# Four-layer graph network: edge networks, weighted products and node sums

A Trainium2 kernel in raw Bass, and a series of changes to it. Each change is traced through the code, then its result is given.

The kernel runs four layers over 6250 nodes and 100000 edges, writing edge rows to DRAM in destination and source order. In each layer PE transposes edge rows into PSUM bank 0 and ACT copies them to SBUF. PE then runs the small edge network's first layer through bank 1, ACT applies its activation, and PE's summed messages are added by DVE to per-tile sums in SBUF. Beside this, SP loads source-order payloads in 49 rounds of four slots into the ring `pay_s`, and Pool scatters each slot to `rows_s`; `payload_in[s]` and `sent[s]` order the two. `stage` drains the calling engine, adds one to `stage_end` and waits for all five engines.

## The inputs

The reference program's inputs, by name, type and shape:

~~~text
x: float32 [6250, 160]
src: int32 [100000]
dst: int32 [100000]
edge_attr_10: float32 [100000, 10]
edge_attr_16: float32 [100000, 16]
edge_attr_3: float32 [100000, 3]
edge_attr_4: float32 [100000, 4]
edge_attr_64: float32 [100000, 64]
edge_attr_8: float32 [100000, 8]
node_vec1: float32 [6250, 1]
node_vec1_n2: float32 [6250, 1]
node_vec1_n3: float32 [6250, 1]
L0_gnn_Wfc1: float32 [16, 64]
L0_gnn_Wfc2: float32 [64, 192]
L0_gnn_Wsc0: float32 [64, 64]
L0_gnn_Wsc1: float32 [32, 32]
L0_gnn_Wl1_0: float32 [64, 64]
L0_gnn_Wl1_1: float32 [32, 32]
L0_gnn_Wl2_s: float32 [96, 64]
L0_gnn_Wl2_v: float32 [96, 32]
L0_gnn_Wa: float32 [96, 1]
L1_gnn_Ws_sc_a: float32 [64, 64]
L1_gnn_Wv_sc_a: float32 [32, 32]
L1_gnn_Ws_sc_c: float32 [64, 64]
L1_gnn_Wv_sc_c: float32 [32, 32]
L1_gnn_Ws_l1_a: float32 [64, 64]
L1_gnn_Wv_l1_a: float32 [32, 32]
L1_gnn_Ws_l1_c: float32 [64, 64]
L1_gnn_Wv_l1_c: float32 [32, 32]
L1_gnn_W_fc1: float32 [10, 100]
L1_gnn_W_fc2: float32 [100, 192]
L1_gnn_Ws_l2_a: float32 [96, 96]
L1_gnn_Wv_l2_a: float32 [96, 96]
L1_gnn_Ws_l2_c: float32 [96, 96]
L1_gnn_Wv_l2_c: float32 [96, 96]
L1_gnn_Ws_l3: float32 [96, 64]
L1_gnn_Wv_l3: float32 [96, 32]
L2_gnn_W_skip0: float32 [64, 96]
L2_gnn_W_skip1: float32 [32, 32]
L2_gnn_W_nl0: float32 [64, 64]
L2_gnn_W_nl1: float32 [32, 32]
L2_gnn_W_fc1: float32 [64, 64]
L2_gnn_W_fc2: float32 [64, 224]
L2_gnn_W_out_s: float32 [96, 96]
L2_gnn_W_out_v: float32 [128, 32]
L3_gnn_Wsc0: float32 [64, 64]
L3_gnn_Wsc1: float32 [32, 32]
L3_gnn_Wl1_0: float32 [64, 64]
L3_gnn_Wl1_1: float32 [32, 32]
L3_gnn_Wfc1: float32 [8, 64]
L3_gnn_Wfc2: float32 [64, 64]
L3_gnn_Wfc3: float32 [64, 192]
L3_gnn_Wl2_s: float32 [96, 64]
L3_gnn_Wl2_v: float32 [96, 32]
L3_gnn_Wa: float32 [96, 1]
~~~

## The kernel

This version passes the check below. Parts that the changes do not touch are left out, as marked.

~~~python
from contextlib import ExitStack
import concourse.bass as bass
from concourse import mybir
ALU = mybir.AluOpType
ACT = mybir.ActivationFunctionType
F32 = mybir.dt.float32
I32 = mybir.dt.int32
I16 = mybir.dt.int16
AX_X = mybir.AxisListType.X
N, E, D = 6250, 100000, 160
S, V = 64, 32
P = 128
NT = -(-N // P)
NREST = N - (NT - 1) * P
EM = 780
EC = EM + 4
REST = P * EM
NLAST = E - REST - P
PAIRS = -(-((E + NT * 255) // 256) // 8) * 8
QUADS = PAIRS // 2
ITERS = PAIRS // 8
SLOTS = (QUADS + 3) * 512
CC = 30
CHUNKS = EM // CC
ES = (CHUNKS + 1) * CC
OFF_BUCKET = 64 * P
HC = 4
RING = 4
ROUNDS = EC // (RING * HC)
IN_EDGES, IN_POST, IN_GAP, IN_PRE = (13, 13), (4, 5), (1, 1), (8, 4)
assert sum(IN_EDGES + IN_POST + IN_GAP + IN_PRE) == ROUNDS
PURE = 20
TILES_PER_FILL = (NT - 1) // (CHUNKS - PURE)
SLOT_OPS = 11
ROW_D = dict(w=40, a16=0, a10=16, a8=26, sh=34, dl=38, idx=39)
ROW_S = dict(w=71, a64=0, sh=64, dl=69, idx=70)
LAYERS = [
# ... lines 38 to 43 left out
PAIR_STEP = ROW_D["w"]
PAIR_ROWS = PAIR_STEP + ROW_D["sh"]
NC_IDENT, NC_TRI, NC_IOTA, NC_ONES, NC_BUCKET, NC_STEP = 0, 128, 256, 384, 512, 512 + NT
STEPC = -(-PAIRS // P)
NCONST = NC_STEP + STEPC
def shape_constants():
    import numpy as np
    c = np.zeros((P, NCONST), np.float32)
    c[:, NC_IDENT:NC_IDENT + P] = np.eye(P)
    c[:, NC_TRI:NC_TRI + P] = np.triu(np.ones((P, P)), 1)
    c[:, NC_IOTA:NC_IOTA + P] = np.arange(1, P + 1)
    c[:, NC_ONES:NC_ONES + P] = 1.0
    c[:, NC_BUCKET:NC_BUCKET + NT] = np.arange(NT)
    c[:, NC_STEP:] = np.arange(STEPC)[None, :] * P + np.arange(P)[:, None]
    return c
def gnn_kernel(nc, A, out):
    with ExitStack() as ctx:
        sem = lambda name: ctx.enter_context(nc.semaphore(name))
        rows_d = nc.dram_tensor("rows_by_dst", (SLOTS, ROW_D["w"]), F32).ap()
        rows_s = nc.dram_tensor("rows_by_src", (SLOTS, ROW_S["w"]), F32).ap()
        table = nc.dram_tensor("node_table", (NT * P, D), F32).ap()
        skip_dram = nc.dram_tensor("node_skip", (NT * P, 192), F32).ap()
        bucket_dram = nc.dram_tensor("bucket_of_pair", (2, STEPC * P), I16).ap()
        TOTAL = 51900
        arena = ctx.enter_context(nc.sbuf_tensor("arena", [P, TOTAL], F32))
# ... lines 69 to 122 left out
        PAY_W = ROW_S["w"] + 1
        keep = EC * 8 + RING * HC * PAY_W
        top[0] = TOTAL - keep
        KEPT = top[0]
        tail = cut(EC, 8)
        pay_s = [cut(HC, PAY_W) for _ in range(RING)]
        B = []
        for L, c in enumerate(LAYERS):
# ... lines 131 to 154 left out
            else:
                b["E0"] = [cut(4, D) for _ in range(2)]
            b["tT"] = [cut(4 if L == 2 else 2, P) for _ in range(2)]
            b["hT"] = [cut(4 if L == 1 else 2, P) for _ in range(2)]
            if L == 3:
                b["h1T"] = [cut(2, P) for _ in range(2)]
            rings_end = top[0]
            top[0] = rings
# ... lines 163 to 175 left out
            if L in (0, 1, 3):
                top[0] = max(top[0], rings + 8000)
            b["ws"] = cut(2, 640) if L != 2 else None
            top[0] = max(top[0], rings_end)
            assert L > 1 or top[0] <= KEPT
            if L == 0:
# ... lines 182 to 191 left out
        bank = ctx.enter_context(nc.psum_tensor("bank", [P, 8, 512], F32))
        onehot_p = bank[:, 2:5, :].rearrange("p a b -> p (a b)")[:, 0:NT * (CC + 1)].rearrange("p (k c) -> p k c", c=CC + 1)
        bucket_p = bank[:, 5, 0:NT]
        f_bank = lambda L, s: 6 + s if L == 0 else 4 + 2 * s
        def w_bank(s):
            return bank[:, 2 + 2 * s:4 + 2 * s, :].rearrange("p g (v w) -> p v g w", v=2)
        def turn_bank(u, n=1):
            return bank[:, 0, P * u:P * (u + n)]
        def hidden_bank(u, n=1):
            return bank[:, 1, P * u:P * (u + n)]
        def hidden2_bank(u, n=1):
            return bank[:, 0, 256 + P * u:256 + P * (u + n)]
        stage_end, front_end = sem("stage_end"), sem("front_end")
        const_in = sem("const_in")
        idx_in, idx_s_in, off_set, zero_set = sem("idx_in"), sem("idx_s_in"), sem("off_set"), sem("zero_set")
        x_in = sem("x_in")
        weights_in = sem("weights_in")
        prefilled_d, prefilled_s = sem("prefilled_d"), sem("prefilled_s")
        dve_step, act_step = sem("dve_step"), sem("act_step")
        totals_done, offsets_done = sem("totals_done"), sem("offsets_done")
        slot_step = [sem(f"slot_step{i}") for i in range(2)]
# ... lines 213 to 219 left out
        stats_ready = sem("stats_ready")
        payload_in = [sem(f"payload_in{i}") for i in range(RING)]
        sent = [sem(f"sent{i}") for i in range(RING)]
        scattered = [sem(f"scattered{i}") for i in range(2)]
        rest_scattered = sem("rest_scattered")
# ... lines 225 to 228 left out
        prod_free = sem("prod_free")
        turned, turned_sb, hidden1, hidden1_sb, hidden2, hidden_sb = (
            sem(n) for n in ("turned", "turned_sb", "hidden1", "hidden1_sb", "hidden2", "hidden_sb"))
        e_scaled, dot_step = sem("e_scaled"), sem("dot_step")
        w_ready, first_products, copies_done, x_ready = sem("w_ready"), sem("first_products"), sem("copies_done"), sem("x_ready")
# ... lines 234 to 237 left out
        table_out = [sem(f"table_out{i}") for i in range(2)]
        agg_zero = sem("agg_zero")
        agg_st, agg_T, aggA_sb, aggB_sb, o_ready, o_tmp, o_gate, o_y = (
            sem(n) for n in ("agg_st", "agg_T", "aggA_sb", "aggB_sb", "o_ready", "o_tmp", "o_gate", "o_y"))
# ... lines 242 to 244 left out
        ENGINES = 5
        def stage(e, n):
            e.drain().then_inc(stage_end, 1)
            e.wait_ge(stage_end, ENGINES * n)
        def front(e):
            e.drain().then_inc(front_end, 1)
            e.wait_ge(front_end, 4)
        class Count:
            def __init__(self, s):
                self.s, self.n = s, 0
            def up(self, ins):
                ins.then_inc(self.s, 1)
                self.n += 1
# ... lines 258 to 261 left out
            def spread(dst, w):
                for m in range(3):
                    r.append((dst[m:96:3, 32 * m:32 * m + 32], w))
# ... lines 265 to 319 left out
        loads_to = [16 * sum(n_loads[:L + 1]) for L in range(4)]
        def first_round(L, part):
            at = 0
            for l in range(L + 1):
                for name, n in (("pre", IN_PRE[l - 1] if l else 0), ("edges", IN_EDGES[l] if l < 2 else 0),
                                ("post", IN_POST[l] if l < 2 else 0), ("gap", IN_GAP[l] if l < 2 else 0)):
                    if (l, name) == (L, part):
                        return at
                    at += n
        def stage_of(L, k):
            return 4 * L + k - 1
        tile_at = lambda t: bass.ds(X0 + t * D, D)
        x_tile = lambda t: arena[:, tile_at(t)]
        def agg_tile(L, t):
            return arena[:, bass.ds(B[L]["agg_off"] + t * LAYERS[L]["aw"], LAYERS[L]["aw"])]
        def out_count(upto, s):
            tiles = NT - NT // 2 if s == 0 else NT // 2
            return sum(16 * tiles * (2 if L == 2 else 1) for L in range(upto))
        def rows_base(L, q):
            return L * (ITERS + (1 if q < 2 else 0))
        def gath_base(L, s):
            return L * (ITERS + (1 if s == 0 else 0))
# ... lines 342 to 347 left out
        def arena_col(off, t):
            return arena[:, off + t:off + t + 1] if isinstance(t, int) else arena[:, bass.ds(t + off, 1)]
        @block.sync
        def _(sp):
            sp.dma_start(const, A["consts"]).then_inc(const_in, 16)
            full = (NT - 1) * P
            def load_index(idx, name, landed):
                sp.dma_start(idx[:, 0:EM], A[name][0:REST].rearrange("(p c) -> p c", c=EM)).then_inc(landed, 16)
                with nc.allow_non_contiguous_dma(reason="the last columns, one index per partition"):
                    sp.dma_start(idx[:, EM:EM + 1], A[name][REST:REST + P].rearrange("(p o) -> p o", o=1)).then_inc(landed, 16)
                    sp.dma_start(idx[0:NLAST, EM + 1:EM + 2], A[name][REST + P:E].rearrange("(p o) -> p o", o=1)).then_inc(landed, 16)
# ... lines 359 to 362 left out
            for name, at, w in (("edge_attr_16", ROW_D["a16"], 16), ("edge_attr_10", ROW_D["a10"], 10),
                                ("edge_attr_8", ROW_D["a8"], 8), ("edge_attr_4", ROW_D["sh"], 4)):
                sp.dma_start(pay_rest[:, 0, at:at + w], A[name][REST:REST + P, :]).then_inc(rest_in, 16)
                sp.dma_start(pay_rest[0:NLAST, 1, at:at + w], A[name][REST + P:E, :]).then_inc(rest_in, 16)
            def prefill(rows, w, landed):
                per = SLOTS * w // P
                whole = per // 2048
                flat = rows.rearrange("(p r) w -> p (r w)", p=P)
                for k in range(0, whole):
                    sp.dma_start(flat[:, 2048 * k:2048 * k + 2048], zrow).then_inc(landed, 16)
                if per % 2048:
                    sp.dma_start(flat[:, 2048 * whole:per], zrow[:, 0:per % 2048]).then_inc(landed, 16)
            sp.wait_ge(zero_set, 3)
            prefill(rows_d, ROW_D["w"], prefilled_d)
# ... lines 377 to 382 left out
            for i, name in enumerate(("node_vec1", "node_vec1_n2", "node_vec1_n3")):
                with nc.allow_non_contiguous_dma(reason="node scalars, one per partition"):
                    sp.dma_start(nv[:, i, 0:NT - 1], A[name][0:full, :].rearrange("(t p) o -> p (t o)", p=P)).then_inc(x_in, 16)
                    sp.dma_start(nv[0:NREST, i, NT - 1:NT], A[name][full:N, :]).then_inc(x_in, 16)
            prefill(rows_s, ROW_S["w"], prefilled_s)
            def turn_buckets(o):
                sp.wait_ge(table_done, o + 1)
                with nc.allow_non_contiguous_dma(reason="a short table"):
                    sp.dma_start(bucket_dram[o, :].rearrange("(c p) -> p c", p=P), step_i).then_inc(step_out, 16)
                sp.wait_ge(step_out, 16 * (o + 1))
                sp.dma_start(bucket_rows[o][0:1, :], bucket_dram[o:o + 1, :]).then_inc(step_in, 16)
                sp.wait_ge(step_in, 16 * (o + 1))
            for o in range(2):
                turn_buckets(o)
            def load_payload(r, s):
                if not (isinstance(r, int) and r == 0):
                    sp.wait_ge(sent[s], r * (16 * HC))
                last = isinstance(r, int) and r == ROUNDS - 1 and s == RING - 1
                col = r * (RING * HC) + HC * s
                if last:
                    sp.dma_start(pay_s[s][:, 0, 0:64], A["edge_attr_64"][REST:REST + P, :]).then_inc(payload_in[s], 16)
                    sp.dma_start(pay_s[s][0:NLAST, 1, 0:64], A["edge_attr_64"][REST + P:E, :]).then_inc(payload_in[s], 16)
                else:
                    sp.dma_start(pay_s[s][:, :, 0:64], A["edge_attr_64"][0:REST, :].rearrange("(p c) w -> p c w", c=EM)[:, bass.ds(col, HC), :]
                                 ).then_inc(payload_in[s], 16)
                sp.dma_start(pay_s[s][:, :, 64:PAY_W], tail[:, bass.ds(col, HC), :]).then_inc(payload_in[s], 16)
            def load_round(r):
                for s in range(RING):
                    load_payload(r, s)
            def load_rounds(first, n):
                if n:
                    with sp.Fori(first, first + n) as r:
                        load_round(r)
            for L, c in enumerate(LAYERS):
                b = B[L]
                sp.wait_ge(agg_zero, max(1, 2 * L))
                with nc.allow_non_contiguous_dma(reason="weights"):
                    for dst, srcw in weight_loads(L):
                        sp.dma_start(dst, srcw).then_inc(weights_in, 16)
                if L in (1, 2):
                    load_rounds(first_round(L - 1, "gap") + 1, IN_GAP[L - 1])
                sp.wait_ge(weights_in, loads_to[L])
                if L == 0:
                    front(sp)
                else:
                    stage(sp, stage_of(L, 1))
                def store(t, s, k):
                    sp.wait_ge(u_ready, k + 2)
                    sp.dma_start(table[bass.ds(t * P, P), :], b["u"][s][:, 0:D]).then_inc(table_out[s], 16)
                    if L == 2:
                        sp.dma_start(skip_dram[bass.ds(t * P, P), :], b["u"][s][:, 160:352]).then_inc(table_out[s], 16)
                def stores(first, n):
                    with sp.Fori(first // 2, (first + n) // 2) as i:
                        for s in range(2):
                            store(i * 2 + s, s, i * 2 + (NT * L + s + 1))
                if L in (1, 2):
                    n, r0 = IN_PRE[L - 1], first_round(L, "pre")
                    per = NT // n // 2
                    def stores_and_round(k, r):
                        for j in range(per):
                            for s in range(2):
                                store(k * (2 * per) + (2 * j + s), s, k * (2 * per) + (NT * L + 2 * j + s + 1))
                            if r is not None:
                                for s in range(RING * j // per, RING * (j + 1) // per):
                                    load_payload(r, s)
                    with sp.Fori(0, n - 2) as k:
                        stores_and_round(k, k + r0 + 1)
                    stores_and_round(n - 2, r0 + n - 1)
                    stores_and_round(n - 1, r0 + n if L == 1 else None)
                    if 2 * per * n < NT - 1:
                        stores(2 * per * n, (NT - 1) - 2 * per * n)
                else:
                    stores(0, NT - 1)
                store(NT - 1, 0, NT * L + NT)
                for s in range(2):
                    sp.wait_ge(table_out[s], out_count(L + 1, s))
                if L == 0:
                    sp.wait_ge(prefilled_s, 16 * -(-(SLOTS * ROW_S["w"] // P) // 2048))
                stage(sp, stage_of(L, 2))
                R = rows_s if L == 2 else rows_d
                w = c["rows"]["w"]
                per_quad = R.rearrange("(q p u) w -> p q (u w)", p=P, u=4)
                def load(q, s, k):
                    sp.wait_ge(x_ready, k)
                    sp.wait_ge(copies_done, k)
                    sp.dma_start(b["rows"][s].rearrange("p a b -> p (a b)"), per_quad[:, q, :] if isinstance(q, int) else
                                 per_quad[:, bass.ds(q, 1), :].rearrange("p a b -> p (a b)")).then_inc(rows_in[s], 16)
                def load_iteration(i, r):
                    for s in range(4):
                        load(i * 4 + s, s, i * 4 + ((QUADS + 1) * L + s + 1))
                        if r is not None:
                            load_payload(r, s)
                moving = IN_EDGES[L] if L < 2 else 0
                if moving:
                    load_iteration(0, first_round(L, "edges") if L == 0 else None)
                    with sp.Fori(1, moving) as i:
                        load_iteration(i, i + first_round(L, "edges"))
                with sp.Fori(moving, ITERS) as i:
                    load_iteration(i, None)
                for s in range(3 if L == 3 else 2):
                    load(QUADS + s, s, (QUADS + 1) * L + QUADS + s + 1)
                if L < 2:
                    load_round(first_round(L, "post"))
                stage(sp, stage_of(L, 3))
                if L < 2:
                    load_rounds(first_round(L, "post") + 1, IN_POST[L])
                if L == 2:
                    def fetch(t, s, k):
                        if k is not None:
                            sp.wait_ge(o_y, k)
                        sp.dma_start(b["sk"][s], skip_dram[bass.ds(t * P, P), :]).then_inc(skip_in[s], 16)
                    fetch(0, 0, None)
                    fetch(1, 1, None)
                    with sp.Fori(0, NT // 2 - 1) as i:
                        for s in range(2):
                            fetch(i * 2 + (s + 2), s, i * 2 + (s + 1))
# ... lines 499 to 505 left out
        def _(pool):
# ... lines 507 to 509 left out
            def scatter_rows(i, s):
                pool.wait_ge(payload_ready, i * 2 + (s + 1))
                pool.sem_inc(pool_steps, 1)
                for j in range(CC):
                    pool.indirect_dma_start(
                        out=rows_d, out_offset=bass.IndirectOffsetOnAxis(ap=adr[s][:, j:j + 1], axis=0),
                        in_=pay_d[s][:, j, :], in_offset=None).then_inc(scattered[s], 16)
            def scatter_rest():
                pool.wait_ge(rest_in, 16 * 8)
                pool.sem_inc(pool_steps, 1)
                pool.wait_ge(rest_ready, 1)
                pool.sem_inc(pool_steps, 1)
                for j, n in ((0, P), (1, NLAST)):
                    pool.indirect_dma_start(
                        out=rows_d, out_offset=bass.IndirectOffsetOnAxis(ap=addr_d[0:n, EM + j:EM + j + 1], axis=0),
                        in_=pay_rest[0:n, j, :], in_offset=None).then_inc(rest_scattered, 16)
            def send(s, j, r):
                last = isinstance(r, int) and r == ROUNDS - 1 and s == RING - 1
                if last and j > 1:
                    return
                n = (P, NLAST)[j] if last else P
                if j == 0:
                    pool.wait_ge(payload_in[s], r * 32 + (48 if last else 32))
                    pool.sem_inc(pool_steps, 1)
                w = ROW_S["w"]
                pool.indirect_dma_start(
                    out=rows_s, out_offset=bass.IndirectOffsetOnAxis(ap=pay_s[s].bitcast(I32)[0:n, j, w:w + 1], axis=0),
                    in_=pay_s[s][0:n, j, 0:w], in_offset=None).then_inc(sent[s], 16)
            def send_rounds(first, n):
                whole = n - 1 if first + n == ROUNDS else n
                with pool.Fori(first, first + whole) as r:
                    for s in range(RING):
                        for j in range(HC):
                            send(s, j, r)
                for r in range(first + whole, first + n):
                    for s in range(RING):
                        for j in range(HC):
                            send(s, j, r)
            for L, c in enumerate(LAYERS):
                b = B[L]
                first = [b["w1"], b["w2"]] + ([b["wmid"]] if L == 3 else []) + [b["ws"], b["pv"], b["oa"], b["om"]] + ([b["oc"]] if L == 2 else [])
                for k, v in enumerate(first):
                    ins = pool.memset(v, 0.0)
                    if k == len(first) - 1:
                        ins.then_inc(agg_zero, 1)
                if L == 0:
                    pool.wait_ge(prefilled_d, 16 * -(-(SLOTS * ROW_D["w"] // P) // 2048))
# ... lines 557 to 564 left out
                else:
                    if L < 3:
                        send_rounds(first_round(L - 1, "gap"), IN_GAP[L - 1])
                    stage(pool, stage_of(L, 1))
                    pool.memset(b["agg"], 0.0).then_inc(agg_zero, 1)
                    if L < 3:
                        send_rounds(first_round(L, "pre"), IN_PRE[L - 1])
                    if L == 2:
                        for s in range(RING):
                            pool.wait_ge(sent[s], 16 * HC * ROUNDS - (16 * (HC - 2) if s == RING - 1 else 0))
                stage(pool, stage_of(L, 2))
                def gather(s, k_rows, k_free, r):
# ... lines 577 to 588 left out
                def gather_iteration(i, r):
                    for s in range(4):
                        gather(s, i * 16 + 16 * (rows_base(L, s) + 1), i * 4 + ((QUADS + 1) * L + s + 1), r)
# ... lines 592 to 602 left out
                    def take(t, s, k):
                        pool.wait_ge(agg_T, k)
                        pool.tensor_copy(b["aggS"][s], agg_tile(L, t)).then_inc(agg_st, 1)
# ... lines 606 to 611 left out
        def _(act):
            act.wait_ge(const_in, 16)
            def load_chunk(k, s):
                for name, st in (("edge_attr_16", st16), ("edge_attr_10", st10), ("edge_attr_8", st8), ("edge_attr_4", st4)):
                    w = A[name].shape[1]
                    act.dma_start(st[s].rearrange("p c w -> p (c w)"),
                                  A[name][0:REST, :].rearrange("(p c) w -> p (c w)", c=EM)[:, bass.ds(k * (CC * w), CC * w)]).then_inc(stage_in[s], 16)
            def fill(i, s, more=True):
                k = i * 2 + s
                cols = bass.ds(k * CC, CC)
# ... lines 622 to 646 left out
            for L, c in enumerate(LAYERS):
# ... lines 648 to 665 left out
                def normed(t, s, k):
                    act.wait_ge(hT_ready, k)
                    act.activation(b["h"][s], x_tile(t), ACT.Relu, bias=arena_col(ln_bias_off, t),
                                   scale=arena_col(ln_rstd_off, t)).then_inc(h_ready, 1)
                def second(t, s, k):
                    act.wait_ge(f_ready, k)
                    act.activation(b["utmp"][s], bank[:, f_bank(L, s) + 1, 0:320], ACT.Copy, scale=arena_col(nv_off + NT, t)).then_inc(f_tmp, 1)
                NB = NT * L
                if L == 0:
# ... lines 675 to 678 left out
                    def fill_and_norm(i, more):
                        for s in range(2):
                            fill(i, s, more)
                            for j in range(TILES_PER_FILL):
                                t = (i - PURE // 2) * (2 * TILES_PER_FILL) + (TILES_PER_FILL * s + j)
                                normed(t, j % 2, t + 1)
                    with act.Fori(PURE // 2, CHUNKS // 2 - 1) as i:
                        fill_and_norm(i, True)
                    fill_and_norm(CHUNKS // 2 - 1, False)
                    normed(NT - 1, 0, NT)
                else:
                    normed(0, 0, NB + 1)
                    normed(1, 1, NB + 2)
                    with act.Fori(0, NT // 2 - 1) as i:
                        for s in range(2):
                            normed(i * 2 + (s + 2), s, i * 2 + (NB + s + 3))
# ... lines 695 to 700 left out
                stage(act, stage_of(L, 2))
                def act_turn(par, kt):
                    act.wait_ge(turned, kt)
                    tT = b["tT"][par]
                    if L == 2:
                        act.activation(tT[0:ROW_S["w"], :, :], turn_bank(0, 4)[0:ROW_S["w"], :].rearrange("p (a b) -> p a b", b=P), ACT.Copy).then_inc(turned_sb, 1)
                    else:
                        act.activation(tT[0:PAIR_ROWS, :, :], turn_bank(0, 2)[0:PAIR_ROWS, :].rearrange("p (a b) -> p a b", b=P),
                                       ACT.Copy).then_inc(turned_sb, 1)
                def act_hidden(par, kh):
                    act.wait_ge(hidden1, kh)
                    first = hidden_bank(0, 2).rearrange("p (a b) -> p a b", b=P)
                    if L == 0:
                        act.activation(b["hT"][par], first, ACT.Silu, scale=0.25).then_inc(hidden_sb, 1)
                    elif L == 1:
                        act.activation(b["hT"][par][0:100, :, :], hidden_bank(0, 4)[0:100, :].rearrange("p (a b) -> p a b", b=P), ACT.Silu).then_inc(hidden_sb, 1)
                    elif L == 2:
                        act.activation(b["hT"][par], first, ACT.Relu).then_inc(hidden_sb, 1)
                    else:
                        act.activation(b["h1T"][par], first, ACT.Gelu_apprx_tanh, scale=8.0 ** -0.5).then_inc(hidden1_sb, 1)
                def act_hidden2(par, kh):
                    act.wait_ge(hidden2, kh)
                    act.activation(b["hT"][par], hidden2_bank(0, 2).rearrange("p (a b) -> p a b", b=P), ACT.Gelu_apprx_tanh,
                                   scale=0.125).then_inc(hidden_sb, 1)
                def act_scale(q, i, k_free):
                    s, gs = q % 2, q % 4
                    act.wait_ge(gath_in[gs], i * 64 + 64 * (gath_base(L, gs) + 1 + q // 4))
                    act.wait_ge(prod_free, k_free)
                    sh = c["rows"]["sh"]
                    for u in range(4):
                        G = b["gath"][gs][:, u, :]
                        col = lambda m: b["rows"][gs][:, u, sh + m:sh + m + 1]
                        if L == 2:
                            act.activation(b["cA"][s][:, u, 2, :], G[:, 64:96], ACT.Copy, scale=col(1))
                            ins = act.activation(b["cB"][s][:, u, 0, :], G[:, 128:160], ACT.Copy, scale=col(1))
                        else:
                            ins = act.activation(b["E0"][s][:, u, :], G, ACT.Copy, scale=col(0))
                    ins.then_inc(e_scaled, 1)
                by_act = c["by_act"]
                def act_last(q, k):
                    act.wait_ge(first_products, k)
                    for u in range(4):
                        for m in range(3 - by_act, 3):
                            sh = c["rows"]["sh"] + m + (0 if L == 2 else 1)
                            v = VM0 + 96 * m
                            ins = act.activation(b["X"][q % 2][:, u, v:v + 64], b["X"][q % 2][:, u, c["xw"] - 64:c["xw"]], ACT.Copy,
                                                 scale=b["rows"][q][:, u, sh:sh + 1])
                    ins.then_inc(copies_done, 1)
                QB, PB = (QUADS + 2) * L, (QUADS + 1) * L
                act_turn(0, QB + 1)
                act_turn(1, QB + 2)
                act_hidden(0, QB + 1)
                if L == 3:
                    act_hidden2(0, 1)
                act_hidden(1, QB + 2)
                if L == 3:
                    act_turn(0, QB + 3)
                    act_hidden2(1, 2)
                    act_hidden(0, QB + 3)
                act_scale(0, 0, PB + 3)
                ahead = 3 if L == 3 else 2
                with act.Fori(0, ITERS) as i:
                    for q in range(4):
                        act_last(q, i * 4 + (PB + q + 1))
                        act_turn((q + ahead) % 2, i * 4 + (QB + q + ahead + 1))
                        act_scale(q + 1, i, i * 4 + (PB + q + 4))
                        if L == 3:
                            act_hidden2(q % 2, i * 4 + (q + 3))
                        act_hidden((q + ahead) % 2, i * 4 + (QB + q + ahead + 1))
                act_last(0, PB + QUADS + 1)
                stage(act, stage_of(L, 3))
                def take(t, s, k):
                    act.wait_ge(agg_T, k)
                    act.activation(b["aggS"][s], agg_tile(L, t), ACT.Copy, scale=arena_col(recip_off, t) if L == 0 else 1.0).then_inc(agg_st, 1)
                def after(t, s, k):
                    if L == 1:
                        act.wait_ge(o_ready, k)
                        act.activation(b["utmp"][s][:, 0:160], bank[:, 4 + s, 160:320], ACT.Copy, scale=arena_col(mask_off + NT, t)).then_inc(o_tmp, 1)
                    if L == 2:
                        act.wait_ge(o_y, k - 2 * NT)
                        act.activation(b["utmp"][s][:, 0:96], b["u"][s][:, 0:96], ACT.Sigmoid).then_inc(o_gate, 1)
# ... lines 782 to 801 left out
        def _(pe):
# ... lines 803 to 805 left out
            for o in range(2):
                pe.wait_ge(totals_done, o + 1)
                pe.matmul(bank[:, 0, 0:NT], tri, totals, start=True, stop=True)
                pe.matmul(bank[:, 1, 0:NT], ones, totals, start=True, stop=True).then_inc(offsets_done, 1)
            front(pe)
            for L, c in enumerate(LAYERS):
                b = B[L]
                if L == 1:
# ... lines 814 to 819 left out
                    for k, (cols, wid) in enumerate(((384, 64), (384, 64), (448, 32), (448, 32))):
                        ins = pe.matmul(bank[0:96, 1, 64 * k:64 * k + wid], lo[0:96, 256 + 96 * k:352 + 96 * k], hi[0:96, cols:cols + wid], start=True, stop=True)
                    ins.then_inc(offsets_done, 1)
                if L:
                    stage(pe, stage_of(L, 1))
                def turn_h(s, k):
                    pe.wait_ge(h_ready, k)
                    pe.transpose(bank[0:96, s, P:2 * P], b["h"][s][:, 64:160], ident)
                    pe.transpose(bank[0:64, s, 0:P], b["h"][s][:, 0:64], ident).then_inc(hT_ready, 1)
                def mix(s, k, kfree):
                    pe.wait_ge(hT_sb, k)
# ... lines 831 to 842 left out
                    for o, l, r in parts:
                        ins = pe.matmul(o, l, r, start=True, stop=True)
                    ins.then_inc(f_ready, 1)
                NB = NT * L
                turn_h(0, NB + 1)
                with pe.Fori(0, NT // 2) as i:
                    for s in range(2):
                        turn_h(1 - s, i * 2 + (NB + s + 2))
# ... lines 851 to 853 left out
                wn = c["wn"]
                QB, PB = (QUADS + 2) * L, (QUADS + 1) * L
                def turn(q, k_rows, k_bank):
                    pe.wait_ge(rows_in[q], k_rows)
                    if k_bank is not None:
                        pe.wait_ge(turned_sb, k_bank)
                    rows = b["rows"][q]
                    if L == 2:
                        for u in range(4):
                            ins = pe.transpose(turn_bank(u)[0:ROW_S["w"], :], rows[:, u, :], ident)
                    else:
                        flat = rows.rearrange("p a b -> p (a b)")
                        for v in range(2):
                            ins = pe.transpose(turn_bank(v)[0:PAIR_ROWS, :],
                                               flat[:, 2 * PAIR_STEP * v:2 * PAIR_STEP * v + PAIR_ROWS], ident)
                    ins.then_inc(turned, 1)
                def first_layer(par, k_turned, k_bank):
                    pe.wait_ge(turned_sb, k_turned)
                    if k_bank is not None:
                        pe.wait_ge(hidden1_sb if L == 3 else hidden_sb, k_bank)
                    tT = b["tT"][par]
                    if L == 2:
                        for g in range(2):
                            ins = pe.matmul(hidden_bank(0, 2)[64 * g:64 * g + 64, :], b["w1"][0:ROW_S["w"], :],
                                            tT[0:ROW_S["w"], g:4:2, :], start=True, stop=True, tile_position=(0, 64 * g))
                    elif L == 1:
                        for u in range(4):
                            ins = pe.matmul(hidden_bank(u)[0:100, :], b["w1"][0:PAIR_ROWS, u % 2, :],
                                            tT[0:PAIR_ROWS, u // 2, :], start=True, stop=True)
                    else:
                        ins = pe.matmul(hidden_bank(0, 2), b["w1"][0:PAIR_ROWS, :], tT[0:PAIR_ROWS, :, :], start=True, stop=True)
                    ins.then_inc(hidden1, 1)
                def second_layer(par, k, k_bank):
                    pe.wait_ge(hidden1_sb, k)
                    pe.wait_ge(turned_sb, k_bank)
                    for v in range(2):
                        ins = pe.matmul(hidden2_bank(v), b["wmid"], b["h1T"][par][:, v, :], start=True, stop=True)
                    ins.then_inc(hidden2, 1)
                def edge_weights(par, k_hidden, k_free):
                    pe.wait_ge(hidden_sb, k_hidden)
                    pe.wait_ge(prod_free, k_free)
                    for v in range(2):
                        for g in range(2):
                            W = w_bank(par)[:, v, g, 0:wn]
                            if L == 1:
                                ins = pe.matmul(W, b["hT"][par][0:100, 2 * v + g, :], b["w2"][0:100, :], start=True, stop=True)
                            else:
                                half = slice(64 * g, 64 * g + 64)
                                ins = pe.matmul(W, b["hT"][par][half, v, :], b["w2"][half, wn * g:wn * g + wn],
                                                start=True, stop=True, tile_position=(64 * g, 0))
                    ins.then_inc(w_ready, 1)
                def sums(s, j, k_x, k_free):
                    pe.wait_ge(x_ready, k_x)
                    pe.wait_ge(copies_done, k_x)
                    pe.wait_ge(summed, k_free)
                    X, Sx = b["X"][s], b["S"][s]
                    for g in range(2):
                        ins = pe.matmul(bank[:, 6 + j, 0:c["aw"]], Sx[:, 2 * j + g, :], X[:, 2 * j + g, 0:c["aw"]], start=g == 0, stop=g == 1)
                    ins.then_inc(sums_ready, 1)
                def rows_count(q):
                    return 16 * (rows_base(L, q % 4) + 1 + q // 4)
                turn(0, rows_count(0), QB if L else None)
                turn(1, rows_count(1), QB + 1)
                first_layer(0, QB + 1, (QB if 0 < L < 3 else None))
                if L == 3:
                    second_layer(0, 1, QB + 2)
                    first_layer(1, QB + 2, 1)
                    edge_weights(0, QB + 1, PB + 3)
                    turn(2, rows_count(2), QB + 2)
                    second_layer(1, 2, QB + 3)
                    first_layer(0, QB + 3, 2)
                else:
                    first_layer(1, QB + 2, QB + 1)
                    edge_weights(0, QB + 1, PB + 3)
                ahead = 3 if L == 3 else 2
                with pe.Fori(0, ITERS) as i:
                    for q in range(4):
                        edge_weights((q + 1) % 2, i * 4 + (QB + q + 2), i * 4 + (PB + q + 4))
                        turn((q + ahead) % 4, i * 16 + rows_count(q + ahead), i * 4 + (QB + q + ahead))
                        sums(q % 2, 0, i * 4 + (PB + q + 5), i * 8 + (PAIRS * L + 2 * q + 1))
                        if L == 3:
                            second_layer(q % 2, i * 4 + (q + 3), i * 4 + (QB + q + 4))
                        first_layer((q + ahead) % 2, i * 4 + (QB + q + ahead + 1), i * 4 + ((0 if L == 3 else QB) + q + ahead))
                        sums(q % 2, 1, i * 4 + (PB + q + 5), i * 8 + (PAIRS * L + 2 * q + 2))
                stage(pe, stage_of(L, 3))
                def turn_sums(s, k):
                    pe.wait_ge(agg_st, k)
                    a = b["aggS"][s]
                    if L == 2:
                        pe.transpose(bank[0:96, 2 * s, 0:P], a[:, CROSS:CROSS + 96], ident)
                    for v in range(4):
                        ins = pe.transpose(bank[0:96, 2 * s + 1, P * v:P * (v + 1)], a[:, 96 * v:96 * v + 96], ident)
                    ins.then_inc(agg_T, 1)
                def outputs(s, k, kfree):
# ... lines 948 to 957 left out
                    else:
                        scal, vect = (lambda a: a[:, 0:65]), (lambda a: a[:, 65:161])
                    pe.matmul(scal(o), Bt[0:96, 0, :], scal(b["oa"][0:96, :]), start=True, stop=True, skip_group_check=True)
                    if L == 2:
                        pe.matmul(vect(o), b["aTA"][s][0:96, :], vect(b["oc"][0:96, :]), start=False, stop=False, skip_group_check=True)
                    for m in range(3):
                        ins = pe.matmul(vect(o), Bt[0:96, 1 + m, :], vect(b["om"][0:96, m, :]), start=False, stop=m == 2, skip_group_check=True)
                    ins.then_inc(o_ready, 1)
                turn_sums(0, NB + 1)
                with pe.Fori(0, NT // 2) as i:
                    for s in range(2):
                        turn_sums(1 - s, i * 2 + (NB + s + 2))
# ... lines 970 to 973 left out
        def _(dve):
            step = Count(dve_step)
            def then(ins):
                step.up(ins)
                dve.wait_ge(dve_step, step.n)
# ... lines 979 to 1003 left out
                def count(k, buf):
                    dve.tensor_scalar(buf[:, 0:EC], bucket[:, 0:EC], bval(k), 0.0, ALU.is_equal, ALU.add,
                                      accum_out=totals[:, bass.ds(k, 1)]).then_inc(dve_step, 1)
# ... lines 1007 to 1076 left out
            def means():
                then(dve.tensor_reduce(ln_sum, x, AX_X, ALU.add))
                then(dve.tensor_scalar(ln_mean, ln_sum, -1.0 / D, None, ALU.mult))
            def mean_of(t0, t1):
                return ln_mean[:, t0:t1].rearrange("p (t o) -> p t o", o=1).to_broadcast([P, t1 - t0, D])
# ... lines 1082 to 1092 left out
            for L, c in enumerate(LAYERS):
# ... lines 1094 to 1105 left out
                def scaled(dst, src, f):
                    dve.tensor_scalar(dst, src, float(f), None, ALU.mult)
                def comps(dst, src, f, m=None):
                    d = dst.rearrange("p (v m) -> p m v", m=3)
                    if m is None:
                        dve.tensor_scalar(d, src.rearrange("p (m v) -> p m v", m=3), float(f), None, ALU.mult)
                    else:
                        dve.tensor_scalar(d[:, m, :], src, float(f), None, ALU.mult)
# ... lines 1114 to 1166 left out
                NB = NT * L
                def evacuate(s, k):
                    dve.wait_ge(hT_ready, k + 2)
                    dve.tensor_copy(b["hTs"][s][0:64, :], bank[0:64, s, 0:P])
                    dve.tensor_copy(b["hTv"][s][0:96, :], bank[0:96, s, P:2 * P]).then_inc(hT_sb, 1)
# ... lines 1172 to 1198 left out
                PB = (QUADS + 1) * L
                rw = c["rows"]
                def products(gs, k_gath, k):
# ... lines 1202 to 1205 left out
                    W = w_bank(s)
# ... lines 1207 to 1247 left out
                def add(s, tile, k_sums, k_prev):
                    dve.wait_ge(sums_ready, k_sums)
                    dve.wait_ge(summed, k_prev)
                    a = agg_tile(L, tile)
                    sm = bank[:, 6 + s, 0:c["aw"]]
                    dve.tensor_tensor(a, a, sm, ALU.add).then_inc(summed, 1)
                brow = bucket_rows[1 if L == 2 else 0]
                def iteration(i):
                    for q in range(4):
                        n = q + 1
                        products(n % 4, i * 64 + 64 * (gath_base(L, n % 4) + 1 + n // 4), i * 4 + (PB + n + 1))
                        for j in range(2):
                            r = 2 * q + j
                            tile = dve.value_load(brow[0:1, bass.ds(i * 8 + r, 1)], min_val=0, max_val=NT - 1)
                            add(j, tile, i * 8 + (PAIRS * L + r + 1), i * 8 + (PAIRS * L + r + 2))
# ... lines 1263 to 1274 left out
                def chunkB(s, k):
                    dve.wait_ge(agg_T, k + 2)
                    if L == 2:
                        dve.tensor_copy(b["aTA"][s][0:96, :], bank[0:96, 2 * s, 0:P]).then_inc(aggA_sb, 1)
                    dve.tensor_copy(b["aTB"][s][0:96, :, :], bank[0:96, 2 * s + 1, :].rearrange("p (a b) -> p a b", b=P)).then_inc(aggB_sb, 1)
# ... lines 1280 to 1312 left out
def kernel(**inputs):
# ... lines 1314 to 1321 left out
    for name, value in host.items():
        a = _np.ascontiguousarray(value)
        arrays[f"in_{name}_dram"] = a
        aps[name] = nc.dram_tensor(f"in_{name}_dram", a.shape, _mybir.dt.from_np(a.dtype), kind="ExternalInput").ap()
    out = nc.dram_tensor("out_0_dram", (N, D), F32, kind="ExternalOutput").ap()
# ... lines 1327 to 1330 left out
~~~

## The check

Each version is built for the chip and then run in the instruction-level simulator with its race detector on. The run must end, and the outputs must be finite and agree with the reference within bounds. A version can fail by a data race (a PSUM bank conflict among them), a semaphore race, a deadlock, NaN or inf, wrong values, a read of memory that it has not written, or a refusal by the build. The simulator fills memory that was never written with NaN and refuses most reads of bytes that still belong to an earlier tile.

## Change 1, to the kernel above

This one passes the check and is taken as given; a later change starts from it.

~~~diff
--- before.py
+++ after.py
@@ -406,13 +406,10 @@
                     sp.dma_start(pay_s[s][:, :, 0:64], A["edge_attr_64"][0:REST, :].rearrange("(p c) w -> p c w", c=EM)[:, bass.ds(col, HC), :]
                                  ).then_inc(payload_in[s], 16)
                 sp.dma_start(pay_s[s][:, :, 64:PAY_W], tail[:, bass.ds(col, HC), :]).then_inc(payload_in[s], 16)
-            def load_round(r):
-                for s in range(RING):
-                    load_payload(r, s)
             def load_rounds(first, n):
-                if n:
-                    with sp.Fori(first, first + n) as r:
-                        load_round(r)
+                with sp.Fori(first, first + n) as r:
+                    for s in range(RING):
+                        load_payload(r, s)
             for L, c in enumerate(LAYERS):
                 b = B[L]
                 sp.wait_ge(agg_zero, max(1, 2 * L))
@@ -420,7 +417,7 @@
                     for dst, srcw in weight_loads(L):
                         sp.dma_start(dst, srcw).then_inc(weights_in, 16)
                 if L in (1, 2):
-                    load_rounds(first_round(L - 1, "gap") + 1, IN_GAP[L - 1])
+                    load_rounds(first_round(L - 1, "gap"), IN_GAP[L - 1])
                 sp.wait_ge(weights_in, loads_to[L])
                 if L == 0:
                     front(sp)
@@ -442,13 +439,11 @@
                         for j in range(per):
                             for s in range(2):
                                 store(k * (2 * per) + (2 * j + s), s, k * (2 * per) + (NT * L + 2 * j + s + 1))
-                            if r is not None:
-                                for s in range(RING * j // per, RING * (j + 1) // per):
-                                    load_payload(r, s)
-                    with sp.Fori(0, n - 2) as k:
-                        stores_and_round(k, k + r0 + 1)
-                    stores_and_round(n - 2, r0 + n - 1)
-                    stores_and_round(n - 1, r0 + n if L == 1 else None)
+                            for s in range(RING * j // per, RING * (j + 1) // per):
+                                load_payload(r, s)
+                    with sp.Fori(0, n - 1) as k:
+                        stores_and_round(k, k + r0)
+                    stores_and_round(n - 1, r0 + n - 1)
                     if 2 * per * n < NT - 1:
                         stores(2 * per * n, (NT - 1) - 2 * per * n)
                 else:
@@ -474,18 +469,16 @@
                             load_payload(r, s)
                 moving = IN_EDGES[L] if L < 2 else 0
                 if moving:
-                    load_iteration(0, first_round(L, "edges") if L == 0 else None)
+                    load_iteration(0, first_round(L, "edges"))
                     with sp.Fori(1, moving) as i:
                         load_iteration(i, i + first_round(L, "edges"))
                 with sp.Fori(moving, ITERS) as i:
                     load_iteration(i, None)
                 for s in range(3 if L == 3 else 2):
                     load(QUADS + s, s, (QUADS + 1) * L + QUADS + s + 1)
-                if L < 2:
-                    load_round(first_round(L, "post"))
                 stage(sp, stage_of(L, 3))
                 if L < 2:
-                    load_rounds(first_round(L, "post") + 1, IN_POST[L])
+                    load_rounds(first_round(L, "post"), IN_POST[L])
                 if L == 2:
                     def fetch(t, s, k):
                         if k is not None:
@@ -874,14 +867,14 @@
                     tT = b["tT"][par]
                     if L == 2:
                         for g in range(2):
-                            ins = pe.matmul(hidden_bank(0, 2)[64 * g:64 * g + 64, :], b["w1"][0:ROW_S["w"], :],
+                            ins = pe.matmul(bank[64 * g:64 * g + 64, 1, 0:256], b["w1"][0:ROW_S["w"], :],
                                             tT[0:ROW_S["w"], g:4:2, :], start=True, stop=True, tile_position=(0, 64 * g))
                     elif L == 1:
                         for u in range(4):
-                            ins = pe.matmul(hidden_bank(u)[0:100, :], b["w1"][0:PAIR_ROWS, u % 2, :],
+                            ins = pe.matmul(bank[0:100, 1, P * u:P * u + P], b["w1"][0:PAIR_ROWS, u % 2, :],
                                             tT[0:PAIR_ROWS, u // 2, :], start=True, stop=True)
                     else:
-                        ins = pe.matmul(hidden_bank(0, 2), b["w1"][0:PAIR_ROWS, :], tT[0:PAIR_ROWS, :, :], start=True, stop=True)
+                        ins = pe.matmul(bank[:, 1, 0:256], b["w1"][0:PAIR_ROWS, :], tT[0:PAIR_ROWS, :, :], start=True, stop=True)
                     ins.then_inc(hidden1, 1)
                 def second_layer(par, k, k_bank):
                     pe.wait_ge(hidden1_sb, k)
~~~

## Change 2, on top of change 1

This one passes the check and is taken as given; some later changes start from it.

~~~diff
--- before.py
+++ after.py
@@ -867,14 +867,14 @@
                     tT = b["tT"][par]
                     if L == 2:
                         for g in range(2):
-                            ins = pe.matmul(bank[64 * g:64 * g + 64, 1, 0:256], b["w1"][0:ROW_S["w"], :],
+                            ins = pe.matmul(hidden_bank(0, 2)[64 * g:64 * g + 64, :], b["w1"][0:ROW_S["w"], :],
                                             tT[0:ROW_S["w"], g:4:2, :], start=True, stop=True, tile_position=(0, 64 * g))
                     elif L == 1:
                         for u in range(4):
-                            ins = pe.matmul(bank[0:100, 1, P * u:P * u + P], b["w1"][0:PAIR_ROWS, u % 2, :],
+                            ins = pe.matmul(hidden_bank(u)[0:100, :], b["w1"][0:PAIR_ROWS, u % 2, :],
                                             tT[0:PAIR_ROWS, u // 2, :], start=True, stop=True)
                     else:
-                        ins = pe.matmul(bank[:, 1, 0:256], b["w1"][0:PAIR_ROWS, :], tT[0:PAIR_ROWS, :, :], start=True, stop=True)
+                        ins = pe.matmul(hidden_bank(0, 2), b["w1"][0:PAIR_ROWS, :], tT[0:PAIR_ROWS, :, :], start=True, stop=True)
                     ins.then_inc(hidden1, 1)
                 def second_layer(par, k, k_bank):
                     pe.wait_ge(hidden1_sb, k)
~~~

## Change 3, to the kernel above

~~~diff
--- before.py
+++ after.py
@@ -442,13 +442,11 @@
                         for j in range(per):
                             for s in range(2):
                                 store(k * (2 * per) + (2 * j + s), s, k * (2 * per) + (NT * L + 2 * j + s + 1))
-                            if r is not None:
-                                for s in range(RING * j // per, RING * (j + 1) // per):
-                                    load_payload(r, s)
-                    with sp.Fori(0, n - 2) as k:
-                        stores_and_round(k, k + r0 + 1)
-                    stores_and_round(n - 2, r0 + n - 1)
-                    stores_and_round(n - 1, r0 + n if L == 1 else None)
+                            for s in range(RING * j // per, RING * (j + 1) // per):
+                                load_payload(r, s)
+                    with sp.Fori(0, n - 1) as k:
+                        stores_and_round(k, k + r0)
+                    stores_and_round(n - 1, r0 + n - 1)
                     if 2 * per * n < NT - 1:
                         stores(2 * per * n, (NT - 1) - 2 * per * n)
                 else:
~~~

The change makes the SP loop of the "pre" phase load rounds `r0` to `r0 + n - 1` instead of `r0 + 1` onward. Two things are to be checked: whether the gap, pre and edges loads together issue each round exactly once, and whether each load into `pay_s[s]` waits on `sent[s]` until the sends reading that buffer have finished.

In layer 1 the gap line still calls `load_rounds(first_round(L - 1, "gap") + 1, IN_GAP[L - 1])`, which loads round 18. The pre loop now starts at `k + r0` with `r0` = 18, so the pre phase loads 18 again and ends at 25. Edges call `load_iteration(0, None)` and continue from 27. Round 18 is issued twice and round 26 never.

Both loads of round 18 into `pay_s[0]` wait for `sent[0]` at 18 * 64 = 1152, the sends of rounds 0 to 17. The gap load met that already and raised `payload_in[0]` to 19 * 32 = 608. Past the stage, Pool's `send(0, 0, 18)` therefore passes its wait for 608 and starts reading `pay_s[0]`. SP does two stores and writes `pay_s[0]` again without waiting for that read's increment from 1152 to 1168.

The repeated bytes are equal, but the load's extra 32 bring `payload_in[0]` to 640, which opens Pool's wait for round 19 before round 19 is loaded. The missing round 26 belongs to the later edges phase, so the unordered write comes first.

Verdict: it fails with a data race.

Result: the version failed with a data race.

~~~text
RaceCondition: Single-core race (core 0)
WRITE(arena) without proper synchronization with prior op READ(arena) that updates sent0 to 1168, but this WRITE only waited on sent0 >= 1152. Both are SDMA packets (numbered per (queue, engine) ring, over the whole run, in the order their producers registered them): prior is packets on SWDGE queue 0 (qPoolDynamic) engines 0,1,2,3,4,5,6,7,8,9,10,11,12,13,14,15 (#1954 on engine 0); current is packets on HWDGE queue of SP (qSPDynamicHW) engines 0,1,2,3,4,5,6,7,8,9,10,11,12,13,14,15 (#544 on engine 0): different DMA queues, and nothing but a waited semaphore orders packets across queues. Remedy:  [cut]
[cut]
~~~

## Change 4, on top of change 2

~~~diff
--- before.py
+++ after.py
@@ -199,8 +199,6 @@
             return bank[:, 0, P * u:P * (u + n)]
         def hidden_bank(u, n=1):
             return bank[:, 1, P * u:P * (u + n)]
-        def hidden2_bank(u, n=1):
-            return bank[:, 0, 256 + P * u:256 + P * (u + n)]
         stage_end, front_end = sem("stage_end"), sem("front_end")
         const_in = sem("const_in")
         idx_in, idx_s_in, off_set, zero_set = sem("idx_in"), sem("idx_s_in"), sem("off_set"), sem("zero_set")
@@ -713,7 +711,7 @@
                         act.activation(b["h1T"][par], first, ACT.Gelu_apprx_tanh, scale=8.0 ** -0.5).then_inc(hidden1_sb, 1)
                 def act_hidden2(par, kh):
                     act.wait_ge(hidden2, kh)
-                    act.activation(b["hT"][par], hidden2_bank(0, 2).rearrange("p (a b) -> p a b", b=P), ACT.Gelu_apprx_tanh,
+                    act.activation(b["hT"][par], hidden_bank(2, 2).rearrange("p (a b) -> p a b", b=P), ACT.Gelu_apprx_tanh,
                                    scale=0.125).then_inc(hidden_sb, 1)
                 def act_scale(q, i, k_free):
                     s, gs = q % 2, q % 4
@@ -878,9 +876,10 @@
                     ins.then_inc(hidden1, 1)
                 def second_layer(par, k, k_bank):
                     pe.wait_ge(hidden1_sb, k)
-                    pe.wait_ge(turned_sb, k_bank)
+                    if k_bank is not None:
+                        pe.wait_ge(hidden_sb, k_bank)
                     for v in range(2):
-                        ins = pe.matmul(hidden2_bank(v), b["wmid"], b["h1T"][par][:, v, :], start=True, stop=True)
+                        ins = pe.matmul(hidden_bank(2 + v), b["wmid"], b["h1T"][par][:, v, :], start=True, stop=True)
                     ins.then_inc(hidden2, 1)
                 def edge_weights(par, k_hidden, k_free):
                     pe.wait_ge(hidden_sb, k_hidden)
@@ -909,11 +908,11 @@
                 turn(1, rows_count(1), QB + 1)
                 first_layer(0, QB + 1, (QB if 0 < L < 3 else None))
                 if L == 3:
-                    second_layer(0, 1, QB + 2)
+                    second_layer(0, 1, None)
                     first_layer(1, QB + 2, 1)
+                    turn(2, rows_count(2), QB + 2)
                     edge_weights(0, QB + 1, PB + 3)
-                    turn(2, rows_count(2), QB + 2)
-                    second_layer(1, 2, QB + 3)
+                    second_layer(1, 2, QB + 1)
                     first_layer(0, QB + 3, 2)
                 else:
                     first_layer(1, QB + 2, QB + 1)
@@ -925,7 +924,7 @@
                         turn((q + ahead) % 4, i * 16 + rows_count(q + ahead), i * 4 + (QB + q + ahead))
                         sums(q % 2, 0, i * 4 + (PB + q + 5), i * 8 + (PAIRS * L + 2 * q + 1))
                         if L == 3:
-                            second_layer(q % 2, i * 4 + (q + 3), i * 4 + (QB + q + 4))
+                            second_layer(q % 2, i * 4 + (q + 3), i * 4 + (QB + q + 2))
                         first_layer((q + ahead) % 2, i * 4 + (QB + q + ahead + 1), i * 4 + ((0 if L == 3 else QB) + q + ahead))
                         sums(q % 2, 1, i * 4 + (PB + q + 5), i * 8 + (PAIRS * L + 2 * q + 2))
                 stage(pe, stage_of(L, 3))
~~~

The change moves layer 3's second hidden output from bank 0 to the upper half of bank 1, with new `second_layer` waits and an earlier `turn(2, ...)`. Two things are to be checked: whether `second_layer`'s `hidden_sb` waits cover `act_hidden2`'s previous read of `hidden_bank(2, 2)`, and whether PE never writes bank 1 while ACT reads any part of it.

In layer 3 only `act_hidden2` raises `hidden_sb`, from `QB` = 222 * 3 = 666. The first `second_layer` has no earlier read to wait for. The second waits for `QB + 1`, and the loop's call number k waits for `QB + k - 1`. Each call waits for every earlier `act_hidden2`, so its own write to columns 256 to 511 is covered.

`first_layer` writes columns 0 to 255 of the same bank 1, all 128 partitions, and has no wait on `hidden_sb` in layer 3. In the prologue PE runs `second_layer(0, 1, None)` and then `first_layer(1, QB + 2, 1)`. That call waits for `hidden1_sb` at 1, which `second_layer` already required. Its wait for `turned_sb` at `QB + 2` is met too, because ACT ran `act_turn(1, QB + 2)` before `act_hidden(0, QB + 1)`.

PE therefore goes straight on to write bank 1 while `hidden2` at 1 releases `act_hidden2(0, 1)`, which reads `hidden_bank(2, 2)`. The Trainium skill's page "PSUM — Partial Sum Buffer" states that two engines on one bank and quadrant collide even at disjoint columns, and that the read can return wrong data.

Verdict: it fails with a data race.

Result: the version failed with a data race.

~~~text
PsumBankConflict: PSUM bank conflict (core 0): Activation READ(bank) and the earlier PE WRITE(bank) both use PSUM bank 1, partitions 0-31, and nothing orders them: the earlier instruction is PE instruction #10847 and engine Activation is only synchronized with PE instructions through #10846. Two engines may not access one 2048-byte PSUM bank within the same 32-partition quadrant at the same time, reads included and whether or not their bytes overlap (here partitions 0-127 on PE and 0-127 on Activation): the bank is one single-ported RAM per partition and the hardware does not arbitrate. On trn2 the NEFF runs to completion and NRT reports TRAINIUM_NC_ERROR_TYPE_PSUM_COLLISION (NRT_EXEC_COMPLETED_WITH_ERR, code 1004), a colliding read can return corrupted data and a colliding Activation or DVE write is mostly dropped; measured for every pairing of a PE write, an Activation read or write and a DVE read or write in one block, clean across quadrants and across banks. Order the two with a semaphore wait, or put them on different banks. (neuron-cc's scheduler fences such pairs, in a pass concourse does not run; Tile serializes the accesses to each PSUM bank.)
[cut]
~~~

## Change 5, on top of change 2

~~~diff
--- before.py
+++ after.py
@@ -439,11 +439,13 @@
                         for j in range(per):
                             for s in range(2):
                                 store(k * (2 * per) + (2 * j + s), s, k * (2 * per) + (NT * L + 2 * j + s + 1))
-                            for s in range(RING * j // per, RING * (j + 1) // per):
-                                load_payload(r, s)
-                    with sp.Fori(0, n - 1) as k:
-                        stores_and_round(k, k + r0)
-                    stores_and_round(n - 1, r0 + n - 1)
+                            if r is not None:
+                                for s in range(RING * j // per, RING * (j + 1) // per):
+                                    load_payload(r, s)
+                    with sp.Fori(0, n - 2) as k:
+                        stores_and_round(k, k + r0 + 1)
+                    stores_and_round(n - 2, r0 + n - 1)
+                    stores_and_round(n - 1, r0 + n if L == 1 else None)
                     if 2 * per * n < NT - 1:
                         stores(2 * per * n, (NT - 1) - 2 * per * n)
                 else:
~~~

The change makes the SP loop of the "pre" phase load one round ahead, from `r0 + 1`, and at layer 1 also load round `r0 + n`. Two things are to be checked: whether round `r0` is loaded before Pool waits for it on `payload_in[s]`, and whether round `r0 + n` is loaded only once across the pre phase and `load_iteration(0, ...)`.

In layer 1, `first_round(1, "pre")` gives `r0` = 18. The gap line of the version it starts from loads round 17 only. The pre loop now begins with `stores_and_round(0, 19)`, so no line loads round 18.

Pool sends round 17 in the gap, which brings `sent[0]` to 18 * 64 = 1152. Past the stage, `send_rounds(first_round(L, "pre"), IN_PRE[L - 1])` starts with `send(0, 0, 18)`, which waits for `payload_in[0]` at 18 * 32 + 32 = 608. Rounds 0 to 17 have brought it to 576. SP issues two stores and enters `load_payload(19, 0)`, which waits for `sent[0]` at 19 * 64 = 1216. The missing 64 are the four sends of round 18 behind Pool's wait. Pool's missing 32 come from a load behind SP's wait, and the circle is closed.

Round 26 is issued by `stores_and_round(n - 1, r0 + n if L == 1 else None)` and again by `load_iteration(0, first_round(L, "edges"))`. That second fault lies at least seven pre iterations later, and SP never leaves the first.

Verdict: it deadlocks.

Result: the version deadlocked.

~~~text
DeadlockException: Deadlock detected!
simulate(): machine quiescent with 5 timeline(s) still parked — deadlock:
  Core 0: SP waits for PL, PL waits for SP.
  The program has branches, so an instruction said to be still to come may never run.
  Core 0: SP is stuck at I-8659 (FusedRegOps, just before kernel.py:406): sent0 (Sem135) is 1152 and must be >= 1216. PL I-2266 (DMACopy, kernel.py:530) would add 16, but comes 2 instructions after I-2263, where PL is stuck; 23 more instructions would add to it.
  Core 0: PL is stuck at I-2263 (EventSemaphore, just before kernel.py:530): payload_in0 (Sem131) is 576 and must be >= 608. SP I-553 (DMACopy, kernel.py:406) would add 16, but comes 1 instruction after I-8659, where SP is stuck; 17 more instructions would add to it.
[cut]
~~~
